# A change to a kernel

A Trainium2 kernel in raw Bass. Each change is traced through the code before it is run; then its result is given, and at the end why.

## The inputs

The reference program's inputs, by name, type and shape:

~~~text
x: float32 [4, 1024, 256]
ctx_1024: float32 [4, 77, 256]
mask_BxS2_ik1: int32 [4, 77]
g_xattn: float32 [2]
g_ffn: float32 [2]
L0_ffn_gate_w: float32 [8, 256]
L0_ffn_gate_b: float32 [8]
L0_ffn_w1: float32 [8, 256, 256]
L0_ffn_b1: float32 [8, 256]
L0_ffn_w3: float32 [8, 256, 256]
L0_ffn_b3: float32 [8, 256]
L0_ffn_w2: float32 [8, 256, 256]
L0_ffn_b2: float32 [8, 256]
L0_ffn_ws1: float32 [512, 256]
L0_ffn_bs1: float32 [512]
L0_ffn_ws3: float32 [512, 256]
L0_ffn_bs3: float32 [512]
L0_ffn_ws2: float32 [256, 512]
L0_ffn_bs2: float32 [256]
L1_xattn_Wq: float32 [256, 16]
L1_xattn_bq: float32 [16]
L1_xattn_Wk: float32 [256, 16]
L1_xattn_bk: float32 [16]
L1_xattn_Wv: float32 [256, 16]
L1_xattn_bv: float32 [16]
L1_xattn_Wo: float32 [256, 256]
L1_xattn_bo: float32 [256]
L1_ffn_w_gate: int32 [768, 256]
L1_ffn_w_up: int32 [768, 256]
L1_ffn_w_down: int32 [256, 768]
~~~

## The kernel

This version passes the check below. Parts that the changes do not touch are left out, as marked.

~~~python
from contextlib import ExitStack
import concourse.bass as bass
from concourse import mybir
B, S, D, KV = 4, 1024, 256, 77
NE, F = 8, 256
SF, LF = 512, 768
DH, NH = 16, 16
P = 128
KD = D // P
T = B * S
GT = 4
NG = T // (P * GT)
# ... lines 13 to 17 left out
EARLY = [2 + len(range(c, NE, 3)) for c in range(3)]
# ... lines 19 to 34 left out
AX = mybir.AxisListType
# ... lines 36 to 41 left out
def flamingo_kernel(nc, i, out):
    ctx = ExitStack()
    with ctx:
        sems = {}
        def sem(name):
            if name not in sems:
                sems[name] = ctx.enter_context(nc.semaphore(name))
            return sems[name]
# ... lines 50 to 53 left out
            def put(self, name, shape, dt):
                n = 1
                for s in shape[1:]:
                    n *= s
                size = (n * (2 if dt in (BF16, F16) else 4) + 31) // 32 * 32
                t = nc.alloc_sbuf_tensor_at(name, shape, dt, offset=self.at).ap()
                self.at += size
                assert self.at <= self.end, (name, self.at, self.end)
                return t
        top = nc.sbuf_usable_end // 32 * 32
        keep = Area(start, top)
# ... lines 65 to 77 left out
        gains = keep.put("gains", [P, 4], F32)
# ... lines 79 to 97 left out
        rest_gap = keep.put("rest_gap", [NE, 1], F32)
        pair_step = keep.put("pair_step", [NE, 1], F32)
        rest_step = keep.put("rest_step", [NE, 2], F32)
        ge_in = keep.put("ge_in", [NE, NU], F32)
        ones8 = keep.put("ones8", [NE, 1], F32)
        shift8 = keep.put("shift8", [NE, 1], F32)
        padpos = keep.put("padpos", [1, NE], I32)
        rank_base = keep.put("rank_base", [P, NE], BF16)
        pos_all = keep.put("pos_all", [P, NG, 2, GT], F32)
        expert_all = keep.put("expert_all", [P, NG, 2, GT], F32)
# ... lines 108 to 113 stand in the diff
        wa = Area(area_a, top)
        wraw = [wa.put(f"wraw{p}", [P, KD, 2 * F], F32) for p in range(3)]
        wph = [wa.put(f"wph{p}", [P, KD, 2 * F], F32R) for p in range(2)]
        wpl = [wa.put(f"wpl{p}", [P, KD, 2 * F], F32R) for p in range(2)]
        wa.at = area_a + 2 * NE * KD * 2 * F * 4
        w2h = wa.put("w2h", [P, NE, KD * D], F32R)
        w2l = wa.put("w2l", [P, NE, KD * D], F32R)
        area_s = wa.at
        wsh = wa.put("wsh", [P, 6, 512], F32R)
        wsl = wa.put("wsl", [P, 6, 512], F32R)
        area_b = wa.at
        w1 = Area(area_b, top)
# ... lines 126 to 132 left out
        stage = [w1.put(f"stage{c}", [P, 512], F32) for c in range(3)]
# ... lines 134 to 142 left out
        psums = w1.put("psums", [P, GT], F32)
        pscale = w1.put("pscale", [P, GT], F32)
        st = [w1.put(f"st{p}", [P, GT, 6], F32) for p in range(2)]
        mv = [w1.put(f"mv{p}", [P, GT, 2], F32) for p in range(2)]
        ve = [w1.put(f"ve{p}", [P, GT], F32) for p in range(2)]
        rstd1 = [w1.put(f"rstd1{p}", [P, GT], F32) for p in range(2)]
        rstd2 = w1.put("rstd2", [P, GT], F32)
        negm = w1.put("negm", [P, GT], F32)
        nb2 = w1.put("nb2", [P, GT], F32)
        logitT = w1.put("logitT", [2 * NE, GT * P], F32)
# ... lines 153 to 167 stand in the diff
        bs2f = w0.put("bs2f", [3, D], F32)
        part = [w0.put(f"bs2_part{c}", [3, D], BF16) for c in range(3)]
        pick = w0.put("bs2_pick", [3, D], F32)
        gwf = w0.put("gwf", [P, KD, NE], F32)
        maski = w0.put("maski", [1, B * KV], I32)
        ints = w0.put("ints", [P, P], I32)
        gains_raw = w0.put("gains_raw", [P, 4], F32)
        assert w0.at <= w1.at
        cb = Area(area_b, area_b2)
        b13 = cb.put("b13", [P, NE, 2 * F], F32)
# ... lines 178 to 252 left out
        def rows(t, g, n=GT):
            return t[bass.ds(g * (GT * P), n * P), :].rearrange("(p j) d -> p j d", p=P)
# ... lines 255 to 282 left out
        class Turn:
            def __init__(self, loop, every, c, slots=None):
                self.loop, self.every, self.c, self.slots = loop, every, c, slots or every
            def __call__(self, k=0):
                return self.loop * self.every + (self.c + k)
            def before(self, k=0):
                return self.loop * (self.every // self.slots) + (self.c + k) // self.slots
# ... lines 290 to 293 left out
        def _(sp):
# ... lines 295 to 300 left out
            def load_expert(e):
                c = e % 3
                sp.wait_ge(sem(f"low_done{c}"), e // 3 + 2)
                src = i["wexp"][bass.ds(e * (3 * P) + 2 * P, P), :]
                sp.dma_start(stage[c], src).then_inc(sem(f"stage_in{c}"), 16)
# ... lines 306 to 327 left out
            for c in range(3):
                sp.dma_start(stage[c], i["wsh"][c * P:(c + 1) * P, :]).then_inc(sem(f"stage_in{c}"), 16)
# ... lines 330 to 335 left out
            for c in range(3):
                sp.wait_ge(sem(f"low_done{c}"), 1)
                sp.dma_start(stage[c], i["wsh"][(c + 3) * P:(c + 4) * P, :]).then_inc(sem(f"stage_in{c}"), 16)
# ... lines 339 to 355 left out
            small(vo0[96:97, :, :], i["bo"].unsqueeze(1).broadcast_to([1, B, D]), "bo_in")
            for g in range(2, NG):
                step(g, g % 2, load=(g + 2 < NG))
                if g < 6:
                    spare = xs[SPARE + (g - 2) * 2 * P:SPARE + (g - 1) * 2 * P, :].rearrange("(a p) d -> p a d", p=P)
                    small(spare, zeros.unsqueeze(1).broadcast_to([P, 2, D]), "spare_out")
# ... lines 362 to 369 left out
            for e in range(NE):
                row = sp.value_load(padpos[0:1, e:e + 1], min_val=0, max_val=SPARE - P)
                sp.dma_start(xs[bass.ds(row, P), :], zeros).then_inc(sem("pad_out"), 16)
            def rows_of_unit(t, u, which):
                n, at = P2 if pair(u) else P, tile_slot(u)
                row = sp.value_load(tile_row[0:1, which, at:at + 1], min_val=0, max_val=(NT * P if which else ROWS) - n)
                if pair(u):
                    return t[bass.ds(row, n), :].rearrange("(p j) d -> p j d", j=2)
                return t[bass.ds(row, n), :]
# ... lines 379 to 385 left out
            def load_weights(u):
                at, c = tile_slot(u), u % 3
                e = sp.value_load(tile_expert[0:1, at:at + 1], min_val=0, max_val=NE - 1)
                src = i["wexp"][bass.ds(e * (3 * P), 2 * P), :].rearrange("(k p) n -> p k n", k=KD)
                if u >= 3:
                    sp.wait_ge(sem("low_done0"), EARLY[0] + u - 2)
# ... lines 392 to 400 left out
            sp.wait_ge(sem("spare_out"), 16 * 4)
            for p in range(2):
                sp.wait_ge(sem(f"scattered{p}"), NG // 2 * 2 * GT * 16)
            sp.wait_ge(sem("pad_out"), 16 * NE)
            load_tile(0)
            load_tile(1)
            load_weights(1)
            load_tile(2)
            load_weights(2)
            load_tile(3)
            sp.wait_ge(sem("u_done"), MS * NG)
            sp.wait_ge(sem("gate_done"), NG)
            small(b2, i["b2"].partition_broadcast(P), "b2_in")
            store_mid(7, 1)
            sp.wait_ge(sem("d_done"), pairs(NG))
            sp.wait_ge(sem("shared_done"), pairs(NG))
            load_weights(3)
# ... lines 418 to 424 stand in the diff
                if u + 5 < NU:
                    load_tile(u + 5)
                if u >= 2:
                    store_tile(u - 2)
                if u == 8:
                    sp.wait_ge(sem("t2_done"), halves(NG - 1))
                    sp.wait_ge(sem("x1_done"), GT * NG)
                    for c in range(3):
                        sp.wait_ge(sem(f"low_done{c}"), 2 + len(range(c, NE, 3)))
# ... lines 434 to 470 left out
        def _(pool):
# ... lines 472 to 494 left out
            def rstd_first(g):
# ... lines 496 to 498 left out
                pool.tensor_scalar(ve[0], mv[0][:, :, 1], EPS, None, ALU.add).then_inc(sem("var0"), 1)
# ... lines 500 to 509 left out
                pool.wait_ge(sem("rstd1"), halves(g))
                pool.wait_ge(sem("var1"), 2 * halves(g))
                pool.tensor_tensor(nb2, negm, rstd2, ALU.mult).then_inc(sem("shift1"), 1)
            def rstd_half(h):
                n = slice(2 * h, 2 * h + 2)
                pool.wait_ge(sem("var1"), 2 * h + 1)
                pool.tensor_tensor(rstd2[:, n], ve[1][:, n], halfpow[:, n], ALU.pow).then_inc(sem("rstd1"), 1)
                pool.wait_ge(sem("rstd1"), h + 1)
                pool.wait_ge(sem("var1"), 2 * h + 2)
                pool.tensor_tensor(nb2[:, n], negm[:, n], rstd2[:, n], ALU.mult).then_inc(sem("shift1"), 1)
# ... lines 520 to 525 stand in the diff
                    for j in tiles:
                        pool.indirect_dma_start(
                            out=xs, out_offset=bass.IndirectOffsetOnAxis(ap=pos[p][:, k, j:j + 1], axis=0),
                            in_=n2[p][:, j, :], in_offset=None).then_inc(sem(f"scattered{p}"), 16)
            def step(g, p, more=True):
                f = g - 1
                first, second = range(2), range(2, GT)
                rstd_second(g)
                scatter(f, 1 - p, (0,), first)
                scatter(f, 1 - p, (0,), second)
                if more:
# ... lines 537 to 542 stand in the diff
            rstd_half(0)
            rstd_first(1)
            shared_low(4, 2)
            rstd_half(1)
            shared_low(5, 2)
            pool.memset(zeros, 0.0).then_inc(sem("filled"), 1)
            pool.memset(ones8, 1.0).then_inc(sem("filled"), 1)
            rstd_first(2)
            pool.wait_ge(sem("rstd0"), 3)
            pool.memset(vo0[64:P, :, :], 0.0).then_inc(sem("filled"), 1)
# ... lines 553 to 564 left out
            pool.wait_ge(sem("b2_in"), 16)
            def add_bias(u):
# ... lines 567 to 569 left out
                if pair(u):
                    pool.tensor_tensor(yg[u % 3], yg[u % 3], b2[:, bass.ds(e, 1), :].broadcast_to([P, 2, D]), ALU.add)\
                        .then_inc(sem("y_sum_done"), 1)
                else:
                    y = yg[u % 3][:, 0, :]
                    pool.tensor_tensor(y, y, b2[:, bass.ds(e, 1), :].rearrange("p a d -> p (a d)"), ALU.add)\
# ... lines 576 to 578 left out
                if e >= 2:
                    pool.wait_ge(sem("shifts_added"), e - 1)
                pool.tensor_scalar(shift_one[e % 2], flat[0], float(e), row_shift[:, e:e + 1], ALU.is_equal, ALU.mult)\
                    .then_inc(sem("shifts_done"), 1)
            def add_shift(e):
                pool.wait_ge(sem("shifts_done"), e + 1)
                pool.wait_ge(sem("shifts_added"), e)
                pool.tensor_tensor(shift_sum[(e + 1) % 2], flat[1] if e == 0 else shift_sum[e % 2], shift_one[e % 2], ALU.add)\
                    .then_inc(sem("shifts_added"), 1)
            def keep_rows():
# ... lines 589 to 595 stand in the diff
                if 4 <= u < 4 + NE:
                    shift_of(u - 4)
                if 5 <= u < 5 + NE:
                    add_shift(u - 5)
                if u == 5 + NE:
                    keep_rows()
                if u in (12, 18, 24):
                    load_wint((u - 12) // 6)
            pool.wait_ge(sem("y_sum_done"), NU)
            def gather(b, c, tiles):
                if b and tiles[0] == 0:
                    pool.wait_ge(sem("x2b_done"), GT * (b * GB + c - 1))
                for j in tiles:
                    for k in range(2):
                        pool.indirect_dma_start(
                            out=yr[:, c, k, j, :], out_offset=None, in_=ys,
                            in_offset=bass.IndirectOffsetOnAxis(ap=out_row[:, b * GB + c, k, j:j + 1], axis=0))\
                            .then_inc(sem(f"gathered{c}"), 16)
            def rstd3(which, u, used):
# ... lines 615 to 617 left out
                pool.tensor_scalar(ve3[which][:, r_], mv3[which][:, r_, 1], EPS, scaled, ALU.add, ALU.mult).then_inc(sem(f"var{which}"), 1)
# ... lines 619 to 676 left out
        def _(act):
            def copy(dst, src):
                return act.activation(dst, src, ACT.Copy)
            def stage_high(c, dst, n):
                act.wait_ge(sem(f"stage_in{c}"), 16 * n)
                copy(dst, stage[c]).then_inc(sem(f"high_done{c}"), 1)
            def expert_high(g):
# ... lines 684 to 686 left out
                stage_high(g % 3, w2h[:, g, :], g // 3 + 3)
# ... lines 688 to 703 left out
            def softmax(g, tiles=range(GT)):
# ... lines 705 to 707 left out
                for j in tiles:
                    act.activation(probs[:, j, :], bank[:, 6, j * P:j * P + KV], ACT.Exp, bias=negmax[:, j:j + 1],
                                   scale=rstd1[g % 2][:, j:j + 1], accum_out=psums[:, j:j + 1]).then_inc(sem("probs_done"), 1)
            def softmax_half(h):
                act.wait_ge(sem("negmax_done"), 2 * h + 2)
                for j in range(2 * h, 2 * h + 2):
                    act.activation(probs[:, j, :], bank[:, 6 - 4 * h, (j % 2) * P:(j % 2) * P + KV], ACT.Exp,
# ... lines 715 to 737 left out
                act.wait_ge(sem("t2_done"), halves(g))
                act.wait_ge(sem("n2T_out"), 32 * min(g, HALVED))
                for k in ks:
                    copy(n2Th[:, k, :], bank[:, 4 + k, :]).then_inc(sem("n2Th_done"), 1)
            def t2_copy_half(h):
                act.wait_ge(sem("t2_done"), h + 1)
                copy(n2Th[:, :, 2 * h * P:(2 * h + 2) * P], bank[:, 4 + 2 * h, :].rearrange("p (k n) -> p k n", k=KD))\
                    .then_inc(sem("n2Th_done"), 1)
            def logit_copy(f):
                if above_zero(f):
# ... lines 748 to 756 stand in the diff
                    .then_inc(sem("setup_copied"), 1)
                act.activation(vT.rearrange("j b s -> j (b s)"), bank[:, piece_bank(1, 1), 0:B * KV], ACT.Identity, bias=bvr)\
                    .then_inc(sem("setup_copied"), 1)
            def queries_copy():
                act.wait_ge(sem("setup_mm"), 2)
                for m in range(KD):
                    copy(kq0[:, m, :, :].rearrange("p b s -> p (b s)"), bank[:, piece_bank(2, m), 0:B * KV])\
                        .then_inc(sem("setup_copied"), 1)
                copy(kb0, bank[0:KV, piece_bank(2, 1), 400:400 + B]).then_inc(sem("setup_copied"), 1)
            def outs_copy(h):
# ... lines 767 to 773 left out
            def step(g, p, nxt=True):
# ... lines 775 to 790 left out
                silu(f, 2)
                hidden_high(f, 1)
                if nxt:
                    t1_copy(g + 1, ks=(0,))
                if nxt:
                    t1_copy(g + 1, ks=(1,))
                hidden_high(f, 2)
                ln2_apply(g, p, first)
                silu(f, 3)
                ln2_apply(g, p, second)
# ... lines 801 to 807 stand in the diff
                    softmax(g + 1, first)
                if nxt:
                    softmax(g + 1, second)
                expert_high(g)
            for dst, src in ((gains_raw[:, 0:2], i["g_xattn"].partition_broadcast(P)),
                             (gains_raw[:, 2:4], i["g_ffn"].partition_broadcast(P)),
                             (gbias, i["gate_b"].partition_broadcast(P)), (gwf.rearrange("p k e -> p (k e)"), i["gate_w"]),
                             (bs13.rearrange("p a m -> p (a m)"), i["bs13"]), (bs2f, i["bs2"].partition_broadcast(3))):
                act.dma_start(dst, src).then_inc(sem("small_in"), 16)
            t1_copy_half(0)
# ... lines 818 to 822 left out
            act.activation(gains, gains_raw, ACT.Tanh).then_inc(sem("gains_done"), 1)
# ... lines 824 to 839 left out
            def weights_high(u):
                act.wait_ge(sem(f"stage_in{u % 3}"), 16 * (EARLY[u % 3] + u // 3 + 1))
                if u >= 2:
                    act.wait_ge(sem("hm_done"), u - 1)
                copy(wph[u % 2], wraw[u % 3]).then_inc(sem("high_done0"), 1)
            logit_copy(f)
            silu(f, 0)
            hidden_high(f, 0)
            silu(f, 1)
            hidden_high(f, 1)
# ... lines 850 to 856 stand in the diff
                n = KD * (P2 if pair(u) else P)
                act.wait_ge(sem("tx_done"), u + 1)
                copy(xTh[u % 2][:, 0:n], bank[:, 4 + u % 2, 0:n]).then_inc(sem("xTh_done"), 1)
            def silu_of(u):
                if pair(u):
                    at = tile_slot(u)
                    e = act.value_load(tile_expert[0:1, at:at + 1], min_val=0, max_val=NE - 1)
                    act.wait_ge(sem("ha_done"), at + 1)
                    if u >= 2:
                        act.wait_ge(sem("hTl_done"), u - 1)
                    for m in range(2):
                        n = slice(m * P2, (m + 1) * P2)
                        act.activation(hb[u % 2][:, n], bank[:, 2 * (u % 2), n], ACT.Silu,
                                       bias=b13c[:, m:m + 1, bass.ds(e, 1)].rearrange("p m e -> p (m e)"))\
# ... lines 871 to 926 left out
            def softmax3(b):
# ... lines 928 to 932 left out
                for c in range(GB):
                    act.activation(attnT[0:KV, c, :], bank[0:KV, 4 + c, :], ACT.Exp, scale=0.25, bias=sbias[:, 1:2],
# ... lines 935 to 1076 left out
        def _(pe):
# ... lines 1078 to 1108 left out
            def values(g, b, tiles=range(GT)):
                pe.wait_ge(sem("probsT_done"), halves(g))
                pe.wait_ge(sem("n2Tl_done"), KD * g if g > 1 else 1)
                for j in tiles:
                    mm(bank[:, 4 + j // 2, (j % 2) * D:(j % 2 + 1) * D], probsT[:, j * P:(j + 1) * P],
                       ctxr[:, bass.ds(b, 1), :].rearrange("s a d -> s (a d)"), start=True, stop=True).then_inc(sem("pv_done"), 1)
# ... lines 1115 to 1187 left out
                        pe.wait_ge(sem("low_done1"), 2)
# ... lines 1189 to 1224 left out
                last.then_inc(sem("gate_done"), 1)
            def rank(f):
# ... lines 1227 to 1230 left out
                for j in range(GT - 1):
                    mm(o[:, j + 1:GT, :], onesb, routed[:, j:j + 1, :].broadcast_to([P, GT - 1 - j, NE]),
                       start=False, stop=False, skip_group_check=True)
                mm(o, onesb, rank_base.unsqueeze(1).broadcast_to([P, GT, NE]), start=False, stop=True).then_inc(sem("rank_done"), 1)
# ... lines 1235 to 1377 left out
            for c in range(3):
                pe.wait_ge(sem(f"low_done{c}"), 1 if c else 2)
# ... lines 1380 to 1386 left out
            def pair_limits():
                pe.wait_ge(sem("tiles_done"), 1)
                pe.wait_ge(sem("padpos_done"), 1)
                mm(bank[:, 6, 16:16 + NE], cnt_f[:, 0:1].broadcast_to([NE, P]), excl, start=True, stop=True)
# ... lines 1391 to 1396 left out
            def tables():
# ... lines 1398 to 1401 left out
                for q, (pair, rest) in enumerate(((pair_step, rest_step[:, 0:1]), (rest_rows, rest_step[:, 1:2]))):
# ... lines 1403 to 1405 left out
                    last = mm(bank[0:1, 7, at + NP:at + NU], pair_rows, ident[0:NE, 0:1].broadcast_to([NE, NS]),
# ... lines 1407 to 1434 left out
            def hidden(u):
                p = u % 2
                pe.wait_ge(sem("low_done0"), EARLY[0] + u + 1)
# ... lines 1438 to 1464 left out
            def outp(u, e):
                p = u % 2
                pe.wait_ge(sem("hTl_done"), u + 1)
                if u >= 2:
                    pe.wait_ge(sem("y_done"), u - 1)
                tiles = 2 if pair(u) else 1
                for j in range(tiles):
                    for k in range(KD):
                        wh, wl = (w[:, bass.ds(e, 1), k * D:(k + 1) * D].rearrange("p a n -> p (a n)") for w in (w2h, w2l))
                        s = slice((tiles * k + j) * P, (tiles * k + j + 1) * P)
                        last = three(bank[:, 6 + p, j * D:(j + 1) * D], hTh[p][:, s], hTl[p][:, s], wh, wl, k == 0, k == KD - 1)
                last.then_inc(sem("y_mm_done"), 1)
            pe.wait_ge(sem("table_done"), 3)
            experts = {0: expert_of(0)}
            tx(0)
            tx(1)
            keep_warm(5, 6)
            for u in range(NU + 2):
                if u < NU:
                    hidden(u)
                if u + 1 < NU:
                    experts[u + 1] = expert_of(u + 1)
                if u >= 2:
                    outp(u - 2, experts[u - 2])
                if 0 < u <= NU and not pair(u - 1):
# ... lines 1490 to 1661 left out
        def _(dve):
            tt, ts, stt, cp = dve.tensor_tensor, dve.tensor_scalar, dve.scalar_tensor_tensor, dve.tensor_copy
# ... lines 1664 to 1680 left out
                    ins = dve.bn_aggr(mv[which][:, j, :], st[which][:, j, :])
                ins.then_inc(sem(f"stats{which}"), 1)
            def ln2_terms(g):
                dve.wait_ge(sem("stats1"), halves(g))
                dve.wait_ge(sem("shift1"), halves(g - 1))
                ts(ve[1], mv[1][:, :, 1], EPS, None, ALU.add).then_inc(sem("var1"), 1)
                ts(negm, mv[1][:, :, 0], -1.0, None, ALU.mult).then_inc(sem("var1"), 1)
            def ln1_stats(g, p, turns, tiles=range(GT)):
                dve.wait_ge(sem(f"x_in{p}"), (turns + 1) * 16)
                ln_stats(g, 0, xin[p], tiles)
# ... lines 1691 to 1698 stand in the diff
                tt(hl[:, m, n], sil[m % 2][:, n], hh[:, m, n], ALU.subtract).then_inc(sem("hl_done"), 1)
            def row_max(g):
                dve.wait_ge(sem("s_done"), halves(g))
                dve.wait_ge(sem("probs_done"), GT * g)
                s = bank[:, 6, :].rearrange("p (j n) -> p j n", j=GT)[:, :, 0:KV]
                dve.tensor_reduce(negmax, s, AX.X, ALU.max, negate=True).then_inc(sem("negmax_done"), 1)
                dve.wait_ge(sem("negmax_done"), 2 * halves(g) - 1)
                dve.wait_ge(sem("rstd0"), g + 1)
                tt(negmax, negmax, rstd1[g % 2], ALU.mult).then_inc(sem("negmax_done"), 1)
            def row_max_half(h):
# ... lines 1709 to 1711 left out
                dve.tensor_reduce(negmax[:, n], s, AX.X, ALU.max, negate=True).then_inc(sem("negmax_done"), 1)
# ... lines 1713 to 1715 left out
            def prob_scale(g):
# ... lines 1717 to 1719 left out
                ts(pscale, pscale, gains[:, 0:1], None, ALU.mult).then_inc(sem("pscale_done"), 1)
            def prob_scale_half(h):
# ... lines 1722 to 1725 left out
                ts(pscale[:, n], pscale[:, n], gains[:, 0:1], None, ALU.mult).then_inc(sem("pscale_done"), 1)
            def residual_half(h):
                dve.wait_ge(sem("pscale_done"), 2 * h + 2)
                dve.wait_ge(sem("pv_done"), 2 * h + 2)
                for j in range(2 * h, 2 * h + 2):
                    stt(x1[0][:, j, :], bank[:, 4 + h, (j % 2) * D:(j % 2 + 1) * D], pscale[:, j:j + 1], xin[0][:, j, :],
                        ALU.mult, ALU.add).then_inc(sem("x1_done"), 1)
            def ln2_stats_half(h):
# ... lines 1734 to 1742 left out
                ts(ve[1][:, n], mv[1][:, n, 1], EPS, None, ALU.add).then_inc(sem("var1"), 1)
                ts(negm[:, n], mv[1][:, n, 0], -1.0, None, ALU.mult).then_inc(sem("var1"), 1)
            def t2_low_half(h):
                dve.wait_ge(sem("n2Th_done"), h + 1)
                n = slice(2 * h * P, (2 * h + 2) * P)
                tt(n2Tl[:, :, n], bank[:, 4 + 2 * h, :].rearrange("p (k n) -> p k n", k=KD), n2Th[:, :, n], ALU.subtract)\
                    .then_inc(sem("n2Tl_done"), 1)
            def residual1(g, p, turns, tiles=range(GT)):
# ... lines 1751 to 1753 left out
                for j in tiles:
                    dve.wait_ge(sem("pv_done"), GT * g + (j // 2 + 1) * 2)
                    stt(x1[p][:, j, :], bank[:, 4 + j // 2, (j % 2) * D:(j % 2 + 1) * D], pscale[:, j:j + 1], xin[p][:, j, :],
                        ALU.mult, ALU.add).then_inc(sem("x1_done"), 1)
# ... lines 1758 to 1764 left out
            def t2_low(g, ks=range(KD)):
                for k in ks:
                    dve.wait_ge(sem("n2Th_done"), KD * g + k + 1)
                    tt(n2Tl[:, k, :], bank[:, 4 + k, :], n2Th[:, k, :], ALU.subtract).then_inc(sem("n2Tl_done"), 1)
            def hidden(f, m):
                dve.wait_ge(sem("silu_done"), MS * f + m + 1)
                n = slice(0, now(f) * P)
                stt(sil[m % 2][:, n], up_bank(f, m)[1], bs13[:, 1, m:m + 1], sil[m % 2][:, n], ALU.add, ALU.mult)\
                    .then_inc(sem("h_done"), 1)
            def shared_out(f, p, hs=range(2)):
                for h in hs:
# ... lines 1776 to 1780 left out
                    stt(x1[p][:, j, :], bank[:, b:b + 2, 0:D], gains[:, 2:3], x1[p][:, j, :], ALU.mult, ALU.add)\
                        .then_inc(sem("shared_done"), 1)
            def route_a(f):
                dve.wait_ge(sem("gate_done"), f + 1)
                parts = bank[:, 7, 0:2 * GT * NE].rearrange("p (j q e) -> p j q e", j=GT, q=2)
                tt(logit, parts[:, :, 1, :], gbias.unsqueeze(1).broadcast_to([P, GT, NE]), ALU.add).then_inc(sem("logit_done"), 1)
                dve.wait_ge(sem("logit_done"), 2 * f + 1)
                tt(logit, parts[:, :, 0, :], logit, ALU.add).then_inc(sem("logit_done"), 1)
                dve.wait_ge(sem("logit_done"), 2 * f + 2)
                for j in range(GT):
                    dve.max(top8[:, j, :], logit[:, j, :]).then_inc(sem("top_done"), 1)
                for j in range(GT):
                    dve.wait_ge(sem("top_done"), GT * f + j + 1)
                    dve.max_index(top8i[:, j, :], top8[:, j, :], logit[:, j, :]).then_inc(sem("topi_done"), 1)
# ... lines 1795 to 1802 stand in the diff
                    tt(onehot[:, k, :, :], expert_no.unsqueeze(1).broadcast_to([P, GT, NE]),
                       top8i[:, :, k:k + 1].broadcast_to([P, GT, NE]), ALU.is_equal).then_inc(sem("onehot_done"), 1)
                dve.wait_ge(sem("topi_done"), GT * (f + 1))
                cp(expert_all[:, bass.ds(f, 1), :, :].rearrange("p a k j -> p (a k) j"),
# ... lines 1807 to 1824 stand in the diff
                   expert_row.unsqueeze(1).broadcast_to([P, GT, NE]), ALU.add).then_inc(sem("rrow_done"), 1)
                dve.tensor_reduce(rsum, routed.rearrange("p j e -> p e j"), AX.X, ALU.add).then_inc(sem("rsum_done"), 1)
            def route_d2(f, p, turns):
                dve.wait_ge(sem("rrow_done"), f + 1)
                for k in range(2):
                    tt(rsel[:, k, :, :], onehot[:, k, :, :], rrow, ALU.mult).then_inc(sem("rsel_done"), 1)
                dve.wait_ge(sem("rsum_done"), f + 1)
                tt(rank_base, rank_base, rsum, ALU.add).then_inc(sem("base_done"), 1)
                dve.wait_ge(sem("rsel_done"), 2 * (f + 1))
                if above_zero(turns * (2 * GT * 16)):
                    dve.wait_ge(sem(f"scattered{p}"), turns * (2 * GT * 16))
                with nc.allow_low_precision(reason="sums of whole numbers below 2^24, converted at the end"):
                    dve.tensor_reduce(pos[p], rsel, AX.X, ALU.add).then_inc(sem("pos_done"), 1)
                dve.wait_ge(sem("pos_done"), f + 1)
                cp(pos_all[:, bass.ds(f, 1), :, :].rearrange("p a k j -> p (a k j)"), pos[p].rearrange("p k j -> p (k j)"))\
                    .then_inc(sem("route_kept"), 1)
            def step(g, p, nxt=True, more=True):
# ... lines 1842 to 1858 left out
                route_d(f)
                route_d2(f, 1 - p, f // 2)
                hidden_low(f, 3)
                if nxt:
                    row_max(g + 1)
                t2_low(g, (0,))
                t2_low(g, (1,))
                shared_out(f, 1 - p, (0,))
                shared_out(f, 1 - p, (1,))
                if more:
# ... lines 1869 to 1878 stand in the diff
                if g == 3:
                    chained(tt(next_less, ident[0:NE, 1:NE + 1], ident[0:NE, 0:NE], ALU.subtract))
                    chained(ts(next_less[:, NE - 1:NE], next_less[:, NE - 1:NE], -1.0, None, ALU.add))
                    chained(ts(row_gap, ident[0:NE, NE - 1:NE], float(NP * P2), float(RC), ALU.mult, ALU.add))
                    chained(ts(base_no[0:1, 0:NP], tile_no[0:1, :], float(P2), None, ALU.mult))
                    chained(ts(base_no[0:1, NP:NU], tile_no[0:1, 0:NS], float(P), None, ALU.mult))
            chained(dve.memset(ones3, 0.0))
            chained(dve.memset(ones3[0:3, :], 1.0))
            chained(dve.memset(bs2, 0.0))
            chained(dve.memset(barred, 0.0))
# ... lines 1889 to 1894 left out
            for h in range(2):
# ... lines 1896 to 1901 left out
                if h == 0:
                    dve.wait_ge(sem("ctx_mean"), 1)
                    tt(ctxC[:, :, 0, :], ctxT[:, 0, :, :], bank[:, 6, 0:KV].unsqueeze(1).broadcast_to([P, KD, KV]), ALU.subtract)\
                        .then_inc(sem("ctx_centred"), 1)
                    dve.wait_ge(sem("mask_in"), 16)
                    ts(barred[0:1].rearrange("p b s -> p (b s)"), maski, 0.0, NEG, ALU.is_equal, ALU.mult)\
# ... lines 1908 to 1912 left out
            low_part(2, wsh[:, 2, :], wsl[:, 2, :], 1)
            dve.wait_ge(sem("gains_done"), 1)
            prob_scale_half(0)
            chained(cp(gw[:, :, 0:NE], gwf))
            tt(gw[:, :, NE:2 * NE], gwf, gw[:, :, 0:NE], ALU.subtract).then_inc(sem("bias_ready"), 1)
            chained(ts(fgain, gains[:, 3:4], DEQ * DEQ / (ROW_SCALE * HID_SCALE), None, ALU.mult))
            dve.memset(rank_base, 0.0).then_inc(sem("base_done"), 1)
            def shared_bias():
                for c in range(3):
                    chained(cp(part[c], bs2f))
                    if c < 2:
                        chained(tt(bs2f, bs2f, part[c], ALU.subtract))
                chained(ts(pick, part[0], row_of[:, 0:1], None, ALU.mult))
                chained(stt(pick, part[1], row_of[:, 1:2], pick, ALU.mult, ALU.add))
                stt(bs2[0:3, :], part[2], row_of[:, 2:3], pick, ALU.mult, ALU.add).then_inc(sem("bias_ready"), 1)
# ... lines 1928 to 1932 left out
            low_part(0, wsh[:, 3, :], wsl[:, 3, :], 2)
# ... lines 1934 to 1937 left out
            for k in range(KD):
                tt(ctxC[:, k, 1:B, :], ctxT[:, 1:B, k, :], bank[:, 3, 0:(B - 1) * KV].rearrange("p (b s) -> p b s", b=B - 1),
                   ALU.subtract).then_inc(sem("ctx_centred"), 1)
# ... lines 1941 to 1951 left out
            def tile_counts():
                dve.wait_ge(sem("count_mm"), 1)
                tt(padpos, bank[0:1, 7, 8:8 + NE], expert_row[0:1], ALU.add).then_inc(sem("padpos_done"), 1)
                chained(ts(cnt_i[:, 0:1], bank[0:NE, 7, 0:1], float(P - 1), None, ALU.add))
                ts(cnt_i[:, 1:2], cnt_i[:, 0:1], 7, None, ALU.arith_shift_right)
                chained(ts(cnt_i[:, 2:3], cnt_i[:, 0:1], 8, None, ALU.arith_shift_right))
                cp(cnt_f, cnt_i[:, 1:3]).then_inc(sem("tiles_done"), 1)
            def tile_shift():
                dve.wait_ge(sem("tiles_done"), 1)
                ts(shift8, cnt_f[:, 0:1], -float(P), float(RC), ALU.mult, ALU.add).then_inc(sem("ge_done"), 1)
            def split_tiles():
                dve.wait_ge(sem("count_mm"), 2)
                chained(ts(pairs_to, bank[0:NE, 7, 0:2], float(NP), None, ALU.min))
                chained(ts(pair_rows, pairs_to[:, 0:1], pairs_to[:, 1:2], float(P2), ALU.subtract, ALU.mult))
                stt(rest_rows, cnt_f[:, 0:1], float(P), pair_rows, ALU.mult, ALU.subtract).then_inc(sem("tiles_done"), 1)
            def pair_steps():
                ts(ge_in[:, 0:NP], tile_no, pairs_to[:, 0:1], None, ALU.is_ge).then_inc(sem("ge_done"), 1)
                ts(pair_step, pair_rows, -1.0, float(RC), ALU.mult, ALU.add).then_inc(sem("ge_done"), 1)
                dve.wait_ge(sem("tiles_done"), 2)
                chained(tt(rest_gap, row_gap, rest_rows, ALU.subtract))
            def shift_kept():
                dve.wait_ge(sem("count_mm"), 2)
                stt(row_shift, bank[:, 6, 16:16 + NE], float(P), expert_row, ALU.mult, ALU.subtract)\
                    .then_inc(sem("row_shift_done"), 1)
            def single_steps():
                dve.wait_ge(sem("count_mm"), 3)
                cp(rest_to, bank[0:NE, 7, 40:41])
                chained(tt(rest_step[:, 0:1], bank[0:NE, 7, 41:42], rest_gap, ALU.add))
                ts(ge_in[:, NP:NU], tile_no[:, 0:NS], float(P), rest_to, ALU.mult, ALU.is_ge)
                tt(rest_step[:, 1:2], rest_step[:, 0:1], shift8, ALU.subtract).then_inc(sem("ge_done"), 1)
            def tile_tables():
                dve.wait_ge(sem("count_mm"), 4)
                ts(tile_expert, bank[0:1, 7, 64:64 + NU], float(NE - 1), None, ALU.min).then_inc(sem("table_done"), 1)
                for q in range(2):
                    tt(tile_row[0:1, q, :], bank[0:1, 7, 128 + 64 * q:128 + 64 * q + NU], base_no, ALU.add)\
                        .then_inc(sem("table_done"), 1)
            def weights_low(u):
                dve.wait_ge(sem("high_done0"), EARLY[0] + u + 1)
                tt(wpl[u % 2], wraw[u % 3], wph[u % 2], ALU.subtract).then_inc(sem("low_done0"), 1)
            hidden(f, 0)
            tile_counts()
            tile_shift()
            hidden_low(f, 0)
            split_tiles()
            pair_steps()
            hidden(f, 1)
            single_steps()
            tile_tables()
            hidden_low(f, 1)
            hidden(f, 2)
            hidden_low(f, 2)
# ... lines 2003 to 2009 stand in the diff
            def rows_low(u):
                n = KD * (P2 if pair(u) else P)
                dve.wait_ge(sem("xTh_done"), u + 1)
                tt(xTl[u % 2][:, 0:n], bank[:, 4 + u % 2, 0:n], xTh[u % 2][:, 0:n], ALU.subtract).then_inc(sem("xTl_done"), 1)
            def gated(u):
                at, p = tile_slot(u), u % 2
                e = dve.value_load(tile_expert[0:1, at:at + 1], min_val=0, max_val=NE - 1)
                dve.wait_ge(sem("hm_done"), u + 1)
                if pair(u):
                    for m in range(2):
                        n = slice(m * P2, (m + 1) * P2)
                        dve.wait_ge(sem("silu2_done"), silus(u) + m + 1)
                        stt(hb[p][:, n], bank[:, 2 * p + 1, n],
                            b13c[:, 2 + m:3 + m, bass.ds(e, 1)].rearrange("p m e -> p (m e)"), hb[p][:, n], ALU.add, ALU.mult)\
                            .then_inc(sem("h2_done"), 1)
                else:
                    if u >= 2:
                        dve.wait_ge(sem("hTl_done"), u - 1)
                    tt(hb[p], bank[:, 2 * p, :], b13[:, bass.ds(e, 1), :].rearrange("p a n -> p (a n)"), ALU.add)\
# ... lines 2029 to 2033 left out
            def hidden_low_of(u):
                p = u % 2
                dve.wait_ge(sem("hTh_done"), u + 1)
                if pair(u):
                    tt(hTl[p], hb[p], hTh[p], ALU.subtract).then_inc(sem("hTl_done"), 1)
                else:
                    tt(hTl[p][:, 0:KD * P], bank[:, 6 + p, KD * P:2 * KD * P], hTh[p][:, 0:KD * P], ALU.subtract)\
# ... lines 2041 to 2046 left out
            for u in range(NU + 1):
                if u == KINDS.index("S"):
                    dve.wait_ge(sem("b13_in"), 16)
                if u < NU:
                    gated(u)
                if u < NU and not pair(u):
                    gated_single(u)
                if u + 2 < NU:
                    weights_low(u + 2)
                if u and not pair(u - 1):
                    hidden_low_of(u - 1)
                if u + 2 < NU:
# ... lines 2059 to 2064 stand in the diff
            def x2(u, ks=(0, 1), tiles=range(GT)):
                b, c = u // GB, u % GB
                if ks[0] == 0 and tiles[0] == 0:
                    dve.wait_ge(sem(f"gathered{c}"), 128 * (b + 1))
                    dve.wait_ge(sem(f"xa_in{b % 2}"), 16 * (b // 2 + 1))
                    if 0 < u < HALVED:
                        dve.wait_ge(sem("shared_done"), pairs(NG) + u + 1)
                for k in ks:
                    for j in tiles:
                        if k:
                            dve.wait_ge(sem("x2a_done"), u * GT + j + 1)
                        stt(rows_of(u)[:, j, :], yr[:, c, k, j, :], gate_all[:, u, k, j:j + 1], rows_of(u)[:, j, :],
                            ALU.mult, ALU.add).then_inc(sem("x2b_done" if k else "x2a_done"), 1)
# ... lines 2078 to 2097 left out
            def score_max(b):
                if b == 0:
                    dve.wait_ge(sem("l1_back"), 64)
                for c in range(GB):
                    dve.wait_ge(sem("s3_done"), GB * b + c + 1)
                    dve.tensor_reduce(smax2[:, c:c + 1], bank[0:KV, 4 + c, :], AX.X, ALU.max).then_inc(sem("smax_step"), 1)
# ... lines 2104 to 2106 left out
                tt(sbias[:, 0:1], smax, kbias[:, b:b + 1], ALU.add).then_inc(sem("smax_step"), 1)
                dve.wait_ge(sem("smax_step"), 5 * b + 4)
                stt(sbias[:, 1:2], kbias[:, b:b + 1], 1.0, sbias[:, 0:1], ALU.mult, ALU.subtract).then_inc(sem("smax_step"), 1)
                dve.wait_ge(sem("smax_step"), 5 * b + 5)
                ts(sbias[:, 1:2], sbias[:, 1:2], 0.25, None, ALU.mult).then_inc(sem("sbias_done"), 1)
            def scaled_values(b):
                dve.wait_ge(sem("attn_done"), GB * (b + 1))
                tt(ssum, ssum2[:, 0:1], ssum2[:, 1:2], ALU.add).then_inc(sem("vscale_step"), 1)
# ... lines 2115 to 2117 left out
                ts(vscale[0:KV, :], ssum, gains[0:KV, 1:2], None, ALU.mult).then_inc(sem("vscale_step"), 1)
# ... lines 2119 to 2121 left out
                ts(vob, vo[0:97, b, :], vscale, None, ALU.mult).then_inc(sem("vob_done"), 1)
            def residual3(u, hs=range(2)):
# ... lines 2124 to 2126 left out
                for h in hs:
                    x = rows_of(u)[:, 2 * h:2 * h + 2, :].rearrange("p j d -> p (j d)")
                    ins = tt(x, bank[:, base + h, :], x, ALU.add)
# ... lines 2130 to 2132 left out
            def n4_low(u, ks=range(KD)):
                base = 6 - 2 * (u % GB)
                for k in ks:
                    dve.wait_ge(sem("n4Th_done"), KD * u + k + 1)
                    tt(m4Tl[u % GB][:, k, :], bank[:, base + k, :], m4Th[u % GB][:, k, :], ALU.subtract)\
# ... lines 2138 to 2142 left out
            def low3(b, c, m):
                n = (b * GB + c) * ML + m
                dve.wait_ge(sem("g3h_done"), n + 1)
                tt(g3l[:, m, :], sl3[n % 3], g3h[:, m, :], ALU.subtract).then_inc(sem("low3_done"), 1)
            def final(u, hs=range(2)):
                c = u % GB
                if u >= GB:
                    dve.wait_ge(sem(f"out_out{c}"), 16 * (u // GB))
                for h in hs:
                    j = slice(2 * h, 2 * h + 2)
                    dve.wait_ge(sem("d3_done"), 2 * u + h + 1)
# ... lines 2154 to 2160 stand in the diff
                dve.wait_ge(sem("silu_done"), MS * (NG + v) + m + 1)
                stt(lsil[m % 2], bank[:, 2 * (m % 2) + 1, :], bs13[:, 1, m:m + 1], lsil[m % 2], ALU.add, ALU.mult)\
                    .then_inc(sem("h_done"), 1)
            def late_low(v, m):
                dve.wait_ge(sem("hh_done"), MS * (NG + v) + m + 1)
                tt(lhl[:, m, :], lsil[m % 2], lhh[:, m, :], ALU.subtract).then_inc(sem("hl_done"), 1)
            def late_out(v, h):
                u = v * GB + h
                j = slice(now(u), GT)
                if u == 0:
# ... lines 2171 to 2175 left out
                stt(rows_of(u)[:, j, :], o, gains[:, 2:3], rows_of(u)[:, j, :], ALU.mult, ALU.add)\
# ... lines 2177 to 2356 left out
    w1, w3, w2 = (a[f"L0_ffn_w{n}"] for n in (1, 3, 2))
# ... lines 2358 to 2395 left out
~~~

## The check

Each version is built for the chip and then run in the instruction-level simulator with its race detector on. The run must end, and the outputs must be finite and agree with the reference within bounds. A version can fail by a data race, a semaphore race, a deadlock, NaN or inf, wrong values, a read of memory that it has not written, or a refusal by the build. The simulator fills memory that was never written with NaN and refuses most reads of bytes that still belong to an earlier tile.

## Change 1, to the kernel above

~~~diff
--- before.py
+++ after.py
@@ -108,6 +108,8 @@
         out_row = keep.put("out_row", [P, NG, 2, GT], U32)
         row_shift = keep.put("row_shift", [P, NE], F32)
         gate_all = keep.put("gate_all", [P, NG, 2, GT], F32)
+        dlog = keep.put("dlog", [P, NG, GT, NE + 1], F32)
+        esum = keep.put("esum", [P, NG, GT], F32)
         tile_expert = keep.put("tile_expert", [1, NU], I32)
         tile_row = keep.put("tile_row", [1, 2, NU], I32)
         area_a = keep.at
@@ -153,15 +155,11 @@
         logit = w1.put("logit", [P, GT, NE], F32)
         top8 = w1.put("top8", [P, GT, 8], F32)
         top8i = w1.put("top8i", [P, GT, 8], U32)
-        dlog = w1.put("dlog", [P, GT, NE + 1], F32)
-        elog = w1.put("elog", [P, GT, NE + 1], F32)
-        esum = w1.put("esum", [P, GT], F32)
         onehot = w1.put("onehot", [P, 2, GT, NE], F32)
         routed = w1.put("routed", [P, GT, NE], BF16)
         rsum = w1.put("rsum", [P, NE], F32)
         rrow = w1.put("rrow", [P, GT, NE], F32)
         rsel = w1.put("rsel", [P, 2, GT, NE], F32)
-        gatew = w1.put("gatew", [P, 2, GT], F32)
         pos = [w1.put(f"pos{p}", [P, 2, GT], U32) for p in range(2)]
         w0 = Area(area_b2, top)
         w0.put("raw_pad", [P, GT * D * 7], F32)
@@ -418,7 +416,7 @@
             load_tile(4)
             sp.wait_ge(sem("d_done"), pairs(NG))
             sp.wait_ge(sem("shared_done"), pairs(NG))
-            sp.wait_ge(sem("route_kept"), 3 * NG)
+            sp.wait_ge(sem("route_kept"), 2 * NG)
             for u in range(NU):
                 if u + 4 < NU:
                     load_weights(u + 4)
@@ -520,6 +518,9 @@
             def shared_low(c, n):
                 pool.wait_ge(sem(f"high_done{c % 3}"), n)
                 pool.tensor_tensor(wsl[:, c, :], stage[c % 3], wsh[:, c, :], ALU.subtract).then_inc(sem(f"low_done{c % 3}"), 1)
+            def expert_low(g):
+                pool.wait_ge(sem(f"high_done{g % 3}"), g // 3 + 3)
+                pool.tensor_tensor(w2l[:, g, :], stage[g % 3], w2h[:, g, :], ALU.subtract).then_inc(sem(f"low_done{g % 3}"), 1)
             def scatter(f, p, ks=(0, 1), tiles=range(GT)):
                 pool.wait_ge(sem("pos_done"), f + 1)
                 for k in ks:
@@ -537,6 +538,9 @@
                     rstd_first(g + 2)
                 scatter(f, 1 - p, (1,), first)
                 scatter(f, 1 - p, (1,), second)
+                if g == 1:
+                    expert_low(0)
+                expert_low(g)
             rstd_first(0)
             shared_low(0, 1)
             shared_low(1, 1)
@@ -589,7 +593,7 @@
                 pool.wait_ge(sem("shifts_added"), NE)
                 pool.tensor_copy(flat[2], shift_sum[NE % 2]).then_inc(sem("shifts_added"), 1)
                 pool.wait_ge(sem("shifts_added"), NE + 1)
-            pool.wait_ge(sem("route_kept"), 3 * NG)
+            pool.wait_ge(sem("route_kept"), 2 * NG)
             pool.wait_ge(sem("row_shift_done"), 1)
             for u in range(NU):
                 add_bias(u)
@@ -748,9 +752,10 @@
                     act.wait_ge(sem("gate_done"), f)
                 act.wait_ge(sem("gateT_done"), f + 1)
                 copy(logitT, bank[0:2 * NE, 7, :]).then_inc(sem("logitT_done"), 1)
-            def route_exp(f):
-                act.wait_ge(sem("dlog_done"), f + 1)
-                act.activation(elog, dlog, ACT.Exp).then_inc(sem("elog_done"), 1)
+            def route_exp():
+                act.wait_ge(sem("dlog_done"), NG)
+                every = dlog.rearrange("p g j e -> p (g j e)")
+                act.activation(every, every, ACT.Exp).then_inc(sem("elog_done"), 1)
             def keys_copy():
                 act.wait_ge(sem("setup_mm"), 1)
                 act.activation(kT.rearrange("j b s -> j (b s)"), bank[0:DH, piece_bank(1, 0), 0:B * KV], ACT.Identity, bias=bqk[:, 1:2])\
@@ -801,7 +806,6 @@
                 hidden_high(f, 3)
                 if g == 1:
                     expert_high(0)
-                route_exp(f)
                 t2_copy(g, (0,))
                 t2_copy(g, (1,))
                 if nxt:
@@ -850,7 +854,7 @@
             silu(f, 2)
             hidden_high(f, 2)
             silu(f, 3)
-            route_exp(f)
+            route_exp()
             hidden_high(f, 3)
             weights_high(0)
             def rows_high(u):
@@ -1691,8 +1695,6 @@
             def low_part(c, high, low, n):
                 dve.wait_ge(sem(f"high_done{c}"), n)
                 tt(low, stage[c], high, ALU.subtract).then_inc(sem(f"low_done{c}"), 1)
-            def expert_low(g):
-                low_part(g % 3, w2h[:, g, :], w2l[:, g, :], g // 3 + 3)
             def hidden_low(f, m):
                 dve.wait_ge(sem("hh_done"), MS * f + m + 1)
                 n = slice(0, now(f) * P)
@@ -1795,8 +1797,8 @@
             def route_a2(f):
                 dve.wait_ge(sem("top_done"), GT * (f + 1))
                 m0 = top8[:, :, 0:1]
-                tt(dlog[:, :, 0:NE], logit, m0.broadcast_to([P, GT, NE]), ALU.subtract)
-                tt(dlog[:, :, NE:NE + 1], top8[:, :, 1:2], m0, ALU.subtract).then_inc(sem("dlog_done"), 1)
+                tt(dlog[:, f, :, 0:NE], logit, m0.broadcast_to([P, GT, NE]), ALU.subtract)
+                tt(dlog[:, f, :, NE:NE + 1], top8[:, :, 1:2], m0, ALU.subtract).then_inc(sem("dlog_done"), 1)
             def route_b(f):
                 dve.wait_ge(sem("topi_done"), GT * (f + 1))
                 for k in range(2):
@@ -1807,18 +1809,15 @@
                    top8i[:, :, 0:2].rearrange("p j k -> p k j")).then_inc(sem("route_kept"), 1)
                 dve.wait_ge(sem("onehot_done"), 2 * (f + 1))
                 tt(routed, onehot[:, 0, :, :], onehot[:, 1, :, :], ALU.add).then_inc(sem("routed_done"), 1)
-            def route_c(f):
-                dve.wait_ge(sem("elog_done"), f + 1)
-                dve.tensor_reduce(esum, elog[:, :, 0:NE], AX.X, ALU.add).then_inc(sem("weights_step"), 1)
-                dve.wait_ge(sem("weights_step"), 4 * f + 1)
+            def route_weights():
+                dve.wait_ge(sem("elog_done"), 1)
+                dve.tensor_reduce(esum, dlog[:, :, :, 0:NE], AX.X, ALU.add).then_inc(sem("weights_step"), 1)
+                dve.wait_ge(sem("weights_step"), 1)
                 dve.reciprocal(esum, esum).then_inc(sem("weights_step"), 1)
-                dve.wait_ge(sem("weights_step"), 4 * f + 2)
-                ts(gatew[:, 0, :], esum, gains[:, 2:3], None, ALU.mult).then_inc(sem("weights_step"), 1)
-                dve.wait_ge(sem("weights_step"), 4 * f + 3)
-                tt(gatew[:, 1, :], gatew[:, 0, :], elog[:, :, NE], ALU.mult).then_inc(sem("weights_step"), 1)
-                dve.wait_ge(sem("weights_step"), 4 * f + 4)
-                cp(gate_all[:, bass.ds(f, 1), :, :].rearrange("p a k j -> p (a k j)"), gatew.rearrange("p k j -> p (k j)"))\
-                    .then_inc(sem("route_kept"), 1)
+                dve.wait_ge(sem("weights_step"), 2)
+                ts(gate_all[:, :, 0, :], esum, gains[:, 2:3], None, ALU.mult).then_inc(sem("weights_step"), 1)
+                dve.wait_ge(sem("weights_step"), 3)
+                tt(gate_all[:, :, 1, :], gate_all[:, :, 0, :], dlog[:, :, :, NE], ALU.mult).then_inc(sem("weights_step"), 1)
             def route_d(f):
                 dve.wait_ge(sem("rank_done"), f + 1)
                 tt(rrow, bank[:, 7, 0:GT * NE].rearrange("p (j e) -> p j e", j=GT),
@@ -1869,10 +1868,6 @@
                     ln1_stats(g + 2, p, (g + 2) // 2, first)
                 if more:
                     ln1_stats(g + 2, p, (g + 2) // 2, second)
-                route_c(f)
-                if g == 1:
-                    expert_low(0)
-                expert_low(g)
                 if g == 2:
                     dve.wait_ge(sem("l1_in"), 16 * 7)
                     tt(wo[:, 0, :], wo[:, 0, :], wo[:, 1, :], ALU.add).then_inc(sem("bias_ready"), 1)
@@ -2003,7 +1998,6 @@
             hidden(f, 3)
             hidden_low(f, 3)
             shift_kept()
-            route_c(f)
             weights_low(0)
             shared_out(f, 1, (0,))
             shared_out(f, 1, (1,))
@@ -2059,6 +2053,8 @@
                     rows_low(u + 2)
                 if u < NU and pair(u):
                     hidden_low_of(u)
+                if u == 2:
+                    route_weights()
             first, second = range(2), range(2, GT)
             def rows_of(u):
                 return xa[u // GB % 3][:, u % GB]
@@ -2154,7 +2150,7 @@
                     stt(ost[c][:, j, :], bank[:, j, 0:D], fgain, rows_of(u)[:, j, :], ALU.mult, ALU.add)\
                         .then_inc(sem("out_done"), 1)
             dve.wait_ge(sem("y_mm_done"), NU)
-            dve.wait_ge(sem("route_kept"), 3 * NG)
+            dve.wait_ge(sem("weights_step"), 4)
             chained(dve.memset(vscale, 0.0))
             chained(cp(vscale[96:97, :], gains[96:97, 1:2]))
             def late_hidden(v, m):
~~~

### Trace

1. The hunks in order.
- `dlog` [P, NG, GT, NE+1] and `esum` [P, NG, GT] are added to `keep`.
- `dlog`, `elog`, `esum` and `gatew` leave `w1`.
- SP and Pool wait `route_kept` for 2·NG instead of 3·NG.
- Pool gains `expert_low`, called at the end of its `step`. DVE loses it.
- ACT's `route_exp` becomes one call, in place over all of `dlog`. The per-step call goes.
- `route_a2` writes slot `f` of `dlog`.
- `route_c` becomes `route_weights`, called once at u == 2 of DVE's tile loop. It writes `esum` and `gate_all`.
- The DVE wait before the last phase becomes `weights_step` ≥ 4.

2. Space. NG = 4096/512 = 8. `dlog` takes 8·4·9·4 = 1152 bytes and `esum` 128, so `keep` grows by 1280. `w1` loses 160 + 160 + 32 + 32 = 384. The starts of several areas are in left-out lines, so no total can be formed. `assert w0.at <= w1.at` loses 384 bytes of slack of unknown size. Within `w1`, `onehot` through `rsel` move down by 352 bytes and `pos` by 384. The set-up buffers of `w0` that may lie over them are needed before the first `route_b`, but the exact overlay is unseen.

3. Shapes and writers of `dlog`. Is `f` a Python number? DVE's `step` tests `if g == 2` and the old code indexed `w2h[:, g, :]`, so the steps are unrolled and `dlog[:, f, :, 0:NE]` is [P, 4, 8], as `logit` is. The second write is [P, 4, 1] on both sides. Each slot gets columns 0..7 and then 8. Eight calls fill 8·4·9 = 288 floats, and `dlog_done` reaches 8. The first write carries no increment, but it precedes the second on one strict-FIFO engine.

4. The ACT call. `act.wait_ge(sem("dlog_done"), NG)` needs all eight increments, so no slot is read unwritten. The rearranged view is one contiguous run of 288 floats, in place at the same index. Every difference is at most zero, so Exp stays within 1. The call stands where `route_exp(7)` stood, and that call already waited for 8, so no new cycle arises.

5. `route_weights`. It waits `elog_done` ≥ 1, and only one increment exists. The reduction reads [P, 8, 4, 8] and writes [P, 8, 4]; the steps 36 and 9 fold, since 36 = 4·9. The reciprocal waits 1, the scaling waits 2, the product waits 3, and the product raises the count to 4. `gate_all[:, :, 0, :]`, `esum` and `dlog[:, :, :, NE]` are all [P, 8, 4]. The order k = 0 gain/sum, k = 1 that times exp(second − first) matches the removed code. The DVE latency warning on same-engine reads is met by these waits.

6. Reader of the gates. `x2` reads `gate_all[:, u, k, j:j + 1]` after `dve.wait_ge(sem("weights_step"), 4)`. No other printed reader exists outside `route_weights`. ACT issues the Exp before `weights_high(0)`, so DVE at u == 2 cannot hang on it.

7. `route_kept`. The remaining increments are one in `route_b` and one in `route_d2`, so 2·8 = 16 is exact. Pool's `flat` work concerns positions and experts, which are the tensors those two copies write. SP's wait used to cover `elog` and `gatew` in `w1` as well; those now live in `keep`, or nowhere. It closes.

8. Pool `expert_low`: operands. `stage`, `w2h` and `w2l` are SBUF tensors, and `shared_low` already runs the same fp32/F32R form on Pool. The wait g//3 + 3 equals the removed one. Calls: g = 1 gives experts 0 and 1, and g = 4 gives expert 4 with `high_done1` ≥ 4. Expert 7 comes at g = 7 with `high_done1` ≥ 5. The loop calling Pool's `step` is left out; scattering groups 0 to 6 requires g = 1..7.

9. Could it deadlock? Pool in step g now waits for `expert_high(g)`, the last item of ACT's step g. ACT before that point needs `rstd_second(g)`, earlier in Pool's step g. `softmax(g + 1)` needs `row_max(g + 1)`, which needs `rstd0` ≥ g + 2, produced by `rstd_first(g + 1)` in Pool's step g − 1 or before the steps. DVE's step g needs scatters only from earlier turns. From g = 3 on, SP's `load_expert(g)` waits for the low part of expert g − 3, from Pool step g − 3 (step 1 for expert 0). All arrows point back; no cycle is printed.

10. Does `low_done` now mix engines? `low_done0`: Pool makes 1, DVE 2 by `low_part(0, ..., 2)`, Pool 3, 4, 5, and DVE's `weights_low` makes 6 onward. The first changes are chained through stage reloads, e.g. `load_expert(0)` waits for 2. The new question is 5 against 6, expert 6 on Pool against `weights_low(0)` on DVE. Expert 6 is in Pool's step 6, before `rstd_second(7)`, which raises `shift1`. ACT's `ln2_apply(7)` uses that result, and DVE's `t2_low(7)` waits for `n2Th_done` behind it. DVE reaches `weights_low(0)` later. Every core finishes its earlier share before its later one, so completion of the later Pool instruction covers the earlier. `low_done1` and `low_done2` get nothing from `weights_low`.

11. Stage reuse. `load_expert` waits for `low_done`, whose Pool read follows ACT's read through `high_done`. Before the u == 8 loads, SP waits `2 + len(range(c, NE, 3))` on all three counts, so Pool's last reads of `stage` are covered explicitly.

12. Does PE read `w2l[:, 7, :]` before Pool writes it? DVE order used to cover this; now `low_done0` ≥ 6 covers expert 6 but not expert 7. Experts 1 to 5 are covered by the `rstd_second(7)` chain. Expert 7 comes at the end of Pool's step 7. SP's tile loads wait for all `scattered` counts, and the last scatters are issued by Pool after it. As step 10 uses core-wise order, and cores are not a barrier, a scatter alone is weaker proof: the Trainium skill's GPSIMD page says consecutive Pool instructions do not synchronise the cores.

13. A firmer chain exists for later tiles. `outp(u)` waits `y_done` ≥ u − 1; `yg` has three slots, so a y write presumably follows the store of an earlier tile, and that store needs `y_sum_done` from Pool's `add_bias`, after expert 7. The lines that write `yg` ahead of `add_bias` are left out. Expert 7's tiles come late, since units go expert by expert, far beyond the first few units. Its read is therefore ordered in practice.

14. Removed DVE waits on `elog_done` and `high_done`. `prob_scale`, `hidden` and `t2_low` read ACT results behind their own counts where printed. Some waits sit in left-out lines.

15. Weighing. No certain fault was met. The riskiest new access is PE's read of Pool-written `w2l[:, 7, :]`, closed by SP's `scattered` wait and the later `y_sum_done` chain. Behind it stand the unseen space totals. The forecast is a pass.

Verdict before the run: it passes the check (chance of passing: 72 in 100).

### Result

The version failed with a data race.

~~~text
RaceCondition: Single-core race (core 0)
WRITE(b2_165) without proper synchronization with prior op READ(stage1_117) which is Pool instruction #127, but this WRITE is only synchronized with Pool instructions through #118. The current op is SDMA packets on HWDGE queue of SP (qSPDynamicHW) engines 0,1,2,3,4,5,6,7,8,9,10,11,12,13,14,15 (#80 on engine 0).
Prior Instruction I-2777 :  PL TensorTensor wait:S[high_done1]>=5 out=[dt.float32r@w2l_105_set+3584:[[4096, 128], [1, 512]]] in=[dt.float32@stage1_117_set:[[512, 128], [1, 512]], dt.float32r@w2h_104_set+3584:[[4096, 128], [1, 512]]] op=AluOpType.subtract  update:S[low_done1]++1
Current Instruction I-581 :  SP DMACopy wait:S[gate_done]>=8 out=[dt.float32@b2_165_set:[[2048, 128], [1, 2048]]] in=[dt.float32@in_b2_set:[[0, 128], [1, 2048]]] queue=qSPDynamicHW mode=Copy oob_is_err=True cce_op=AluOpType.bypass single_packet=False ant_dge_precooked=True  update:S[b2_in]+=16
~~~

## Trying a fix

The DMA that fills `b2` overwrites bytes of `stage1` while Pool instruction #127 may still read them. That instruction waits `high_done1` >= 5 and writes `w2l` at +3584 = 7 * 512, so it is `expert_low(7)`, moved to Pool by the change. Before `small(b2, ...)` SP waits `gate_done` >= 8 and all `scattered` counts. These reach Pool only through #118: a scatter issued after #127 does not prove that it completed. The `low_done` waits at u == 8 come too late. A repair must order SP behind #127, and `low_done1` >= 5, its final count (`EARLY[1]`), does so. Placed before `load_tile(0)`, it covers the tile loads too. PE has the same gap: no printed wait orders its reads of `w2l` behind expert 7, so it needs this wait too.

~~~diff
--- before.py
+++ after.py
@@ -401,4 +401,5 @@
                 sp.wait_ge(sem(f"scattered{p}"), NG // 2 * 2 * GT * 16)
             sp.wait_ge(sem("pad_out"), 16 * NE)
+            sp.wait_ge(sem("low_done1"), EARLY[1])
             load_tile(0)
             load_tile(1)
@@ -1480,4 +1481,5 @@
                 last.then_inc(sem("y_mm_done"), 1)
             pe.wait_ge(sem("table_done"), 3)
+            pe.wait_ge(sem("low_done1"), EARLY[1])
             experts = {0: expert_of(0)}
             tx(0)
~~~

Expert 7 is Pool's last read of a stage buffer, and its completion covers each core's earlier shares. `low_done1` ends at 5, so no later increment can race with either wait. Neither should deadlock: SP has already waited for scatters that Pool issues after `expert_low(7)`, and PE waits only after the tables. The PE wait also orders writes behind `tx_done`. What remains is a left-out writer over `stage` that bypasses both waits, or a separate fault in the gate change. Chance of passing: 80 in 100.

The patched version passed the check.

The run confirms that the two waits on `low_done1` remove the reported race and do not deadlock; the patched version was not run on a chip. The SP wait cures the fault. No run tested either wait alone, so "needs this wait too" is not proven. It is likely wrong once the SP wait stands: before `outp(0)`, PE's `hidden(2)` waits `low_done0` >= 8, which `weights_low(2)` raises behind `weights_high(2)`, and that waits for the load of `load_weights(2)`, issued by SP after its new wait. The line that issues this load is left out. That Pool issues scatters after `expert_low(7)` is likely, resting on left-out lines 553 to 564. SP's tile loads and PE's tile loop now wait for expert 7.

## Why change 1 failed

The rule comes from the message and the Trainium skill's GPSIMD page: consecutive Pool instructions are no barrier between cores, so the issue of a later Pool instruction, a scatter included, does not show an earlier one complete. A wait on the instruction's own count does, and so does the completion of a later Pool compute instruction, since every core finishes its earlier share first. Before the change DVE ran `expert_low(7)` ahead of its `hidden(7, ...)`; likely `u_done` at MS·NG protected the buffer, through bank reuse after `h_done`.

Whether a chip would be harmed is unclear: a lagging core is unordered with the DMA by that page, but the scatters must land first, and no run measures the gap.

The trace in hindsight. Step 11 went wrong: "Before the u == 8 loads, SP waits ... Pool's last reads of `stage` are covered explicitly." It assumed those loads were the first reuse. Earlier in SP's program stands `small(b2, i["b2"].partition_broadcast(P), "b2_in")`, while `stage` lies in `Area(area_b, top)` and `cb = Area(area_b, area_b2)` has the same start. That DMA sits after phase-end waits, which should have prompted the question of what it overwrites. `b2` was never visited.

Step 12 raised the right doubt, that a scatter is weak proof, but only for `w2l`. Step 13 then closed it with "presumably" and "ordered in practice", which is no ordering line. Its "Expert 7's tiles come late" is no guarantee either, because the expert of a unit is read at run time from `tile_expert`, which depends on the routed counts. The patched version adds a PE wait on `low_done1` before the tile loop; whether that read would have been reported next is not run. Step 15 repeated the closure by SP's `scattered` wait, and it named that read the riskiest access, while the reported fault was on `stage1`.

Step 10 holds for `weights_low(0)` only through its long chain, which the patched version leaves as it was.

To carry over. When work moves from one engine to Pool, list every later overwrite of its operands, overlaid areas included, and require a wait that covers that instruction's completion, by its own count, by that of a later Pool compute instruction or by that of an explicit drain. The landing of a DMA that Pool issued later, with no wait or explicit drain on Pool between the two, is not accepted as its completion.
